# A change to a kernel

A Trainium2 kernel in raw Bass. Each change is traced through the code before it is run; then its result is given, and at the end why.

## The inputs

From the reference program:

~~~python
kernel_name = 'mk_vit_tower_d1_tok_img768_r4_ecd18a'
~~~

The reference program's inputs, by name, type and shape:

~~~text
x: float32 [2, 32, 128, 128]
L0_tok_conv_w: float32 [128, 32, 8, 8]
L0_tok_conv_b: float32 [128]
L0_tok_ln1_g: float32 [2, 128]
L0_tok_ln1_b: float32 [2, 128]
L0_tok_qkv_w: float32 [2, 128, 1536]
L0_tok_out_w: float32 [2, 512, 128]
L0_tok_out_b: float32 [2, 128]
L0_tok_ln2_g: float32 [2, 128]
L0_tok_ln2_b: float32 [2, 128]
L0_tok_ff1_w: float32 [2, 128, 512]
L0_tok_ff1_b: float32 [2, 512]
L0_tok_ff2_w: float32 [2, 512, 128]
L0_tok_ff2_b: float32 [2, 128]
L0_tok_lnf_g: float32 [128]
L0_tok_lnf_b: float32 [128]
L0_tok_head_w: float32 [128, 192]
L0_tok_head_b: float32 [192]
L0_attn_W_qkv: float32 [192, 576]
L0_attn_W_out: float32 [192, 192]
L0_attn_b_out: float32 [192]
L0_ffn_w_fc: float32 [768, 192]
L0_ffn_b_fc: float32 [768]
L0_ffn_w_proj: float32 [192, 768]
L0_ffn_b_proj: float32 [192]
L0_ffn_alpha_e: float32 [3]
L0_ffn_alpha_r: float32 [3]
~~~

## The kernel

This version passes the check below. Parts that the changes do not touch are left out, as marked.

~~~python
from contextlib import ExitStack
import numpy as np
import concourse.bass as bass
from concourse import mybir
F32 = mybir.dt.float32
F32R = mybir.dt.float32r
U8 = mybir.dt.uint8
ALU = mybir.AluOpType
ACT = mybir.ActivationFunctionType
AX_X = mybir.AxisListType.X
P = 128
IMAGES, LAYERS = 2, 2
CHANNELS, SIDE, PATCH = 32, 128, 8
TOKENS = (SIDE // PATCH) ** 2
TILES = TOKENS // P
D = 128
KCONV = CHANNELS * PATCH * PATCH // P
HEADS, DH = 8, 64
# ... lines 19 to 21 left out
FC = FF // P
E = 192
EC = 96
ECH = E // EC
REST = E - P
EP = P + 2 * REST
EPC = EP // P
# ... lines 29 to 36 left out
STEPS = IMAGES * LAYERS
V_ORDER = (0, 2, 1, 3, 4, 6, 5, 7)
# ... lines 39 to 43 left out
ROW, _at = {}, 0
for _name, _n in (("out_b", LAYERS * D), ("ff2_b", LAYERS * D), ("head_b", E), ("b_out", E), ("b_proj", E)):
    ROW[_name] = _at
    _at += _n
NROW = _at
# ... lines 49 to 59 left out
def build(nc, small, embed0, patches1, qkv_w, rest_w, rows, mix, fc_w, proj_w, head_w, aqkv_w, aout_w, out):
    with ExitStack() as ctx:
        def sb(name, shape, dt=F32):
            return ctx.enter_context(nc.sbuf_tensor(name, shape, dt))
        def sem(name):
            return ctx.enter_context(nc.semaphore(name))
        def sems(name):
            return [sem(f"{name}{i}") for i in range(IMAGES)]
        def per_image(name, shape):
            return [sb(f"{name}{i}", shape) for i in range(IMAGES)]
# ... lines 70 to 72 left out
        ident = small_sb[:, 0:P]
        headmask = small_sb[0:EC, P:P + EC]
        def col(name, n=0, parts=P):
            at = P + EC + COL[name][0] + n
            return small_sb[0:parts, at:at + 1]
# ... lines 78 to 88 left out
        aqkvw_parts = parts("aqkvw", [P, EPC, 3 * E])
        fcw_parts = parts("fcw", [P, EPC, HMAX])
        restw = [sb(f"restw{l}", [P, PAIRS * D + FF + FC * D]) for l in range(LAYERS)]
        rows_sb = sb("rows_sb", [P, NROW])
        mix_sb = sb("mix_sb", [P, NMIX, MIX], U8)
        conv_b = small_sb[:, CONV_B_AT:NSMALL]
        projw_raw = sb("projw_raw", [P, HC, E])
        headw = sb("headw", [P, E])
        aoutw = sb("aoutw", [EC, ECH, E])
        ones = sb("ones", [P, E])
        minus_half = sb("minus_half", [P, TILES])
        table_in = sb("table_in", [P, TILES])
        alpha = sb("alpha", [P, MIX])
        weighted = sb("weighted", [P, NMIX, MIX])
        coef = sb("coef", [P, NMIX])
        fc_mix = coef[:, FC_MIX:PROJ_MIX].rearrange("p (c s) -> p c s", c=EPC)
        proj_mix = coef[:, PROJ_MIX:BIAS_MIX].rearrange("p (c s) -> p c s", c=HC)
        bias_mix = coef[:, BIAS_MIX:NMIX]
        fcw = fcw_raw
# ... lines 108 to 113 stand in the diff
            return restw[l][:, PAIRS * D:PAIRS * D + FF]
        def ff2w(l, c):
            at = PAIRS * D + FF + c * D
            return restw[l][:, at:at + D]
        x = per_image("x", [P, TILES, D])
        xb = per_image("xb", [P, TILES, D])
        h = per_image("h", [P, TILES, E])
        hb = per_image("hb", [P, TILES, E])
# ... lines 122 to 128 stand in the diff
        yT3_end = [sb(f"yT3_end{i}", [P, TOKENS], F32R) for i in range(IMAGES)]
        nkmax = per_image("nkmax", [P, PAIRS])
        kexp = shared("kexp", [P, PAIRS, TOKENS])
        ksum = per_image("ksum", [P, PAIRS])
        rksum = per_image("rksum", [P, PAIRS])
        ktok = shared("ktok", [P, TILES, INNER])
        vtok = shared("vtok", [P, TILES, INNER])
        nqmax = per_image("nqmax", [P, TILES, HEADS])
        q = shared("q", [P, TILES, INNER])
        qsum = per_image("qsum", [P, TILES, HEADS])
        rqsum = per_image("rqsum", [P, TILES, HEADS])
# ... lines 140 to 144 left out
        hid = shared("hid", [P, FC, TOKENS])
# ... lines 146 to 158 left out
        bank = [ctx.enter_context(nc.psum_tensor(f"bank{i}", [P, 512], F32)) for i in range(8)]
        KB, QB, VB = bank[0:2], bank[2:4], bank[4:6]
        SB_, CB = bank[6], bank[7]
        EMB = [KB, [SB_, CB]]
        XB, WB = [VB[0], QB[1]], [VB[1], SB_]
        FF2, FF2_LAST = KB, VB
        HB = [KB[0], SB_]
        T3, T4 = [KB[1], KB[0]], [SB_, CB]
        FB = [[SB_, CB, KB[0]], [KB[0], KB[1], SB_]]
        loaded = {n: sem(f"loaded_{n}") for n in (
# ... lines 169 to 171 left out
        consts_set = sem("consts_set")
        eps_set = sem("eps_set")
        table_loaded = sem("table_loaded")
        mixing = sem("mixing")
        split_hi, split_lo = ({n: sem(f"{n}_{part}") for n in ("qkv0_q", "qkv0_k", "qkv0_v", "qkv1", "ff1_0", "ff1_1", "aqkv", "fc")}
                              for part in ("hi", "lo"))
        fc_mixed = sem("fc_mixed")
        mixed_weights = sem("mixed_weights")
        conv_done = sem("conv_done")
        x_ready = sems("x_ready")
        moments, rstd_ready, xn_ready, turned, tile0_ready, tile1_ready, norm_ready, yT_lo_ready = (
            sems(n) for n in ("moments", "rstd_ready", "xn_ready", "turned", "tile0_ready", "tile1_ready",
                              "norm_ready", "yT_lo_ready"))
        hi3_ready = [sem(f"hi3_ready{c}") for c in range(EPC)]
        end_zeroed = sem("end_zeroed")
# ... lines 187 to 190 left out
        nqmax_ready, qsub_ready, qexp_ready, qsum_ready, rqsum_ready = (
            sem(n) for n in ("nqmax_ready", "qsub_ready", "qexp_ready", "qsum_ready", "rqsum_ready"))
        def step(l, i):
            return IMAGES * l + i
        q_turned, qT_ready, ctx_done, ctxs_ready, cw_done, rksum_ready, cw_ready, cw1_ready, att_done = (
            sems(n) for n in ("q_turned", "qT_ready", "ctx_done", "ctxs_ready", "cw_done", "rksum_ready",
                              "cw_ready", "cw1_ready", "att_done"))
        x_mid, ff1_done, hid_ready, ff2_done, x_new = (
            sems(n) for n in ("x_mid", "ff1_done", "hid_ready", "ff2_done", "x_new"))
# ... lines 200 to 205 stand in the diff
        kv3_done, kv3_ready, z3_chain, qz3_ready = (
            sem(n) for n in ("kv3_done", "kv3_ready", "z3_chain", "qz3_ready"))
        ksum3_done = sem("ksum3_done")
        cw3_done, cw3_ready, qz3_turned, qzT3_ready, out3_done, fc_done, hid3_ready, proj_done = (
            sem(n) for n in ("cw3_done", "cw3_ready", "qz3_turned", "qzT3_ready", "out3_done", "fc_done",
                             "hid3_ready", "proj_done"))
        def LN1(l):
            return 2 * l
        def LN2(l):
            return 2 * l + 1
        LNF, LN3, LN4 = 2 * LAYERS, 2 * LAYERS + 1, 2 * LAYERS + 2
        TURNED = {LNF: 3 * LAYERS + 1, LN3: 3 * LAYERS + 3, LN4: 3 * LAYERS + 5}
        TURNED.update({LN1(l): 3 * l + 2 for l in range(LAYERS)})
# ... lines 219 to 226 stand in the diff
        THIRDS = {n: slice(j * INNER, (j + 1) * INNER) for j, n in enumerate("qkv")}
        block = ctx.enter_context(nc.Block())
        @block.sync
        def _(sp):
            for j in range(CONV_PIECES):
                at = slice(CONV_AT[j], CONV_AT[j + 1])
                sp.dma_start(embed_sb[:, at, :], embed0[:, at, :]).then_inc(loaded[f"embed{j}"], 16)
                if j == CONV_PIECES - 3:
                    sp.dma_start(small_sb[:], small).then_inc(loaded["small"], 16)
            def second(j):
                at = slice(SECOND_AT[j], SECOND_AT[j + 1])
                sp.dma_start(patches1_sb[:, at, :], patches1[:, at, :]).then_inc(loaded[f"second{j}"], 16)
            def qkv0(n):
                at = slice("qkv".index(n) * INNER, ("qkv".index(n) + 1) * INNER)
                sp.dma_start(qkvw[0][:, at], qkv_w[0][:, at]).then_inc(loaded[f"qkv0_{n}"], 16)
# ... lines 242 to 248 left out
            sp.dma_start(rows_sb[:], rows.to_broadcast([P, NROW])).then_inc(loaded["rows"], 16)
            sp.dma_start(restw[0][:], rest_w[0]).then_inc(loaded["rest0"], 16)
            sp.dma_start(qkvw[1][:], qkv_w[1]).then_inc(loaded["qkv1"], 16)
            sp.dma_start(mix_sb[:], mix).then_inc(loaded["mix"], 16)
            sp.dma_start(restw[1][:], rest_w[1]).then_inc(loaded["rest1"], 16)
            sp.dma_start(headw[:], head_w).then_inc(loaded["head"], 16)
            sp.dma_start(projw_raw[:], proj_w).then_inc(loaded["proj"], 16)
            sp.dma_start(aoutw[:], aout_w).then_inc(loaded["aout"], 16)
            sp.wait_ge(conv_done, IMAGES * TILES)
            sp.dma_start(aqkvw, aqkv_w).then_inc(loaded["aqkv"], 16)
            sp.dma_start(fcw_raw, fc_w).then_inc(loaded["fc"], 16)
# ... lines 260 to 265 left out
        def _(pe):
# ... lines 267 to 269 left out
            def weight_left(dst, which, left, right, chunks=1):
                w, y = PARTS[which]
                for n in range(chunks):
                    mm = nc.tensor.matmul(dst, left(w, n), right(y, n), **ends(which, n, chunks))
                return mm
            def weight_right(dst, which, left, right, chunks=1):
                w, y = PARTS[which]
                for n in range(chunks):
                    mm = nc.tensor.matmul(dst, left(y, n), right(w, n), **ends(which, n, chunks))
# ... lines 279 to 283 left out
            def conv(i, first=0, last=KCONV):
                for c in range(first, last):
                    if i == 0 and c in CONV_AT:
                        pe.wait_ge(loaded[f"embed{CONV_AT.index(c)}"], 16)
                    if i == 1 and c in SECOND_AT:
                        pe.wait_ge(loaded[f"second{SECOND_AT.index(c)}"], 16)
                    patches = embed_sb[:, c, D:] if i == 0 else patches1_sb[:, c, :]
                    for t in range(TILES):
                        mm = nc.tensor.matmul(EMB[i][t][:, 0:D], patches[:, t * P:(t + 1) * P], embed_sb[:, c, 0:D],
                                              start=(c == 0), stop=(c == KCONV - 1))
                        if c == KCONV - 1:
                            mm.then_inc(conv_done, 1)
            def turn_norm1(i, l, banks):
                for t in range(TILES):
                    pe.wait_ge(xn_ready[i], XN[LN1(l)] + t + 1)
                    nc.tensor.transpose(banks[t][:, t * P:(t + 1) * P], xn[i][:, t, 0:D], ident).then_inc(turned[i], 1)
            def turn_norm(i, n, dst):
                for t in range(TILES):
                    pe.wait_ge(xn_ready[i], XN[n] + t + 1)
# ... lines 303 to 312 stand in the diff
                return weight_left(KB[c // 2][:, (c % 2) * TOKENS:(c % 2 + 1) * TOKENS], which,
                                   lambda part, n: qkvw_parts[l][part][:, at:at + P],
                                   lambda part, n: (yT_hi, yT_lo)[part][i][:])
            def k_chunk(l, i, c):
                k_part(l, i, c, "high")
# ... lines 318 to 325 left out
            def turn_k(l, i):
                pe.wait_ge(kexp_ready[i], PAIRS * (l + 1))
                for t in range(TILES):
                    for c in range(PAIRS):
                        mm = nc.tensor.transpose(KB[t][:, c * P:(c + 1) * P], kexp[i][:, c, t * P:(t + 1) * P], ident)
                    mm.then_inc(k_turned[i], 1)
            def context(l, i, t):
                pe.wait_ge((vtok_even_ready, vtok_odd_ready)[t][i], l + 1)
                pe.wait_ge(ktok_ready[i], TILES * l + t + 1)
                for p in range(PAIRS):
                    for a in range(2):
                        head = V_ORDER[2 * p + a]
                        mm = nc.tensor.matmul(XB[t][a * DH:(a + 1) * DH, p * DH:(p + 1) * DH],
                                              vtok[i][:, t, (2 * p + a) * DH:(2 * p + a + 1) * DH],
                                              ktok[i][:, t, head * DH:(head + 1) * DH], start=True, stop=True)
                mm.then_inc(ctx_done[i], 1)
            def context_out(l, i):
                pe.wait_ge(loaded[f"rest{l}"], 16)
                pe.wait_ge(ctxs_ready[i], l + 1)
                for c in range(0, PAIRS, 2):
                    for a, b in ((0, 0), (1, 1), (0, 1), (1, 0)):
                        rows, p = slice(a * DH, (a + 1) * DH), c + b
                        mm = nc.tensor.matmul(WB[a][b * DH:(b + 1) * DH, (c // 2) * D:(c // 2 + 1) * D],
                                              ctxs[i][rows, p, :], outw(l, p)[rows, :], start=True, stop=True)
                mm.then_inc(cw_done[i], 1)
            def turn_q(l, i, t):
                pe.wait_ge(qn_ready[i], TILES * l + t + 1)
                for c in range(PAIRS):
                    mm = nc.tensor.transpose(QB[t][:, c * P:(c + 1) * P], qn[i][:, t, c * P:(c + 1) * P], ident)
                mm.then_inc(q_turned[i], 1)
            def attend(l, i, t):
                pe.wait_ge(qT_ready[i], TILES * l + t + 1)
                for k, c in enumerate((0, 2, 1, 3)):
# ... lines 359 to 362 left out
                    mm = nc.tensor.matmul(VB[t][:, 0:D], qT[i][:, t, c * P:(c + 1) * P],
                                          cw[i][:, c, :], start=(k == 0), stop=(k == PAIRS - 1))
                mm.then_inc(att_done[i], 1)
# ... lines 366 to 370 left out
            def ff1(l, i):
                pe.wait_ge(split_lo[f"ff1_{l}"], 1)
                pe.wait_ge(norm_ready[i], 2 * l + 1)
                ff1_part(l, i, 2, "high")
                ff1_part(l, i, 2, "weight_low")
                pe.wait_ge(norm_ready[i], 2 * l + 2)
                ff1_part(l, i, 0, "high")
                ff1_part(l, i, 0, "weight_low")
                pe.wait_ge(yT_lo_ready[i], LOW[LN2(l)])
# ... lines 380 to 387 left out
            def ff2(l, i, banks):
                for c, t in ((0, 0), (0, 1), (1, 1), (1, 0), (2, 0), (3, 0), (2, 1), (3, 1)):
                    pe.wait_ge(hid_ready[i], FC * l + c + 1)
                    mm = nc.tensor.matmul(banks[t][:, 0:D], hid[i][:, c, t * P:(t + 1) * P],
                                          ff2w(l, c), start=(c == 0), stop=(c == FC - 1))
                    if c == FC - 1:
                        mm.then_inc(ff2_done[i], 1)
            def head(i):
                pe.wait_ge(loaded["head"], 16)
                pe.wait_ge(norm_ready[i], 2 * LAYERS + 1)
# ... lines 398 to 404 stand in the diff
                return [(yT3_lo[i], 0, 0), (yT3_end[i], 0, 1), (yT3_end[i], 1, 1)]
            def product3(dst, i, which, tokens, weights, at, weight_is_left):
                order = parts3(i, which)
                for k, (y, part, c) in enumerate(order):
                    pair = (y[:, tokens], weights[part][:, c, at])
                    left, right = pair[::-1] if weight_is_left else pair
                    mm = nc.tensor.matmul(dst, left, right, start=(which == "high" and k == 0),
                                          stop=(which == "low" and k == len(order) - 1))
                return mm
# ... lines 414 to 417 left out
            def wait_norm3(i, n):
                pe.wait_ge(hi3_ready[0], hi3_count(i, n))
            def wait_norm3_low(i, n):
                pe.wait_ge(yT_lo_ready[i], LOW[n])
            def qk3(i):
                pe.wait_ge(split_lo["aqkv"], EPC)
                pe.wait_ge(end_zeroed, 2)
                wait_norm3(i, LN3)
                qk3_part(i, 0, "high")
                qk3_part(i, 1, "high")
                wait_norm3_low(i, LN3)
                for t in range(TILES):
                    qk3_part(i, t, "low").then_inc(qk3_done, 1)
            def k3_over_tokens(i):
                pe.wait_ge(qk3_ready, TILES * i + TILES)
                for t in range(TILES):
                    mm = nc.tensor.matmul(KB[1][:, 0:E], ones[:, 0:P], ktok[i][:, t, E:2 * E],
                                          start=(t == 0), stop=(t == TILES - 1))
                mm.then_inc(ksum3_done, 1)
            def context3(i):
                pe.wait_ge(v3_ready, TILES * i + TILES)
                for c in range(ECH):
                    for t in range(TILES):
                        mm = nc.tensor.matmul(KB[0][0:EC, c * EC:(c + 1) * EC], v3[i][:, t, c * EC:(c + 1) * EC],
                                              ktok[i][:, t, E + c * EC:E + (c + 1) * EC],
                                              start=(t == 0), stop=(t == TILES - 1))
                mm.then_inc(kv3_done, 1)
            def context_out3(i):
                pe.wait_ge(loaded["aout"], 16)
                pe.wait_ge(kv3_ready, i + 1)
                for c in range(ECH):
                    mm = nc.tensor.matmul(VB[0][0:EC, c * E:(c + 1) * E], kv3[i][:, c, :], aoutw[:, c, :],
                                          start=True, stop=True)
                mm.then_inc(cw3_done, 1)
            def turn_q3(i):
                pe.wait_ge(qz3_ready, i + 1)
                for t in range(TILES):
                    for c in range(ECH):
                        at = c * TOKENS + t * P
                        mm = nc.tensor.transpose(QB[0][0:EC, at:at + P], qz3[i][:, t, c * EC:(c + 1) * EC], ident)
                mm.then_inc(qz3_turned, 1)
            def attend3(i):
                pe.wait_ge(cw3_ready, i + 1)
                pe.wait_ge(qzT3_ready, i + 1)
                for t in range(TILES):
                    for c in range(ECH):
                        mm = nc.tensor.matmul(VB[1][:, t * E:(t + 1) * E], qzT3[i][:, c, t * P:(t + 1) * P],
# ... lines 465 to 472 left out
            def proj3(i, c, tiles=range(TILES)):
                pe.wait_ge(hid3_ready, HC * i + c + 1)
                for t in tiles:
                    mm = nc.tensor.matmul(QB[t][:, 0:E], hid3[i][:, c, t * P:(t + 1) * P],
# ... lines 477 to 485 left out
            for s in range(STEPS):
# ... lines 487 to 537 left out
                turn_q(l, i, 0)
                if s == 0:
                    pe.wait_ge(x_ready[1], TILES)
                context_out(l, i)
                turn_q(l, i, 1)
# ... lines 543 to 550 stand in the diff
            turn_norm3(0, LN3, T3)
            ff2(1, 1, FF2_LAST)
            qk3(0)
            turn_norm(1, LNF, CB)
            pe.wait_ge(x_new[1], TILES * LAYERS)
# ... lines 556 to 558 left out
            head(1)
# ... lines 560 to 564 left out
            turn_norm3(1, LN3, T3)
# ... lines 566 to 569 left out
            pe.wait_ge(h2_ready[0], 1)
# ... lines 571 to 575 left out
            pe.wait_ge(split_lo["fc"], EPC)
            wait_norm3(0, LN4)
            wait_norm3_low(0, LN4)
# ... lines 579 to 593 left out
            wait_norm3(1, LN4)
            for hc in (0, 2):
                fc3_part(1, hc, "high")
            wait_norm3_low(1, LN4)
# ... lines 598 to 611 left out
        def _(dve):
            def add_moments(i, n, src, t, width, ready, count):
                dve.wait_ge(ready, count)
                if n in (LN1(0), LN3):
                    dve.wait_ge(eps_set, 2 * IMAGES * TILES)
                nc.vector.bn_stats(stats[width][i][:, t, 0:6], src[:, t, 0:width]).then_inc(moments[i], 1)
            def close_moments(i, n, t, width, count):
                dve.wait_ge(moments[i], 2 * TILES * n + count)
                nc.vector.bn_aggr(mv[i][:, t, :], stats[width][i][:, t, :]).then_inc(moments[i], 1)
            def norm_stats(i, n, src, width, ready, count, per_tile):
                for t in range(TILES):
                    add_moments(i, n, src, t, width, ready, count + t * per_tile)
                for t in range(TILES):
                    close_moments(i, n, t, width, t + 1)
            def norm_apply(i, n, src, width):
                dve.wait_ge(rstd_ready[i], n + 1)
# ... lines 628 to 636 stand in the diff
                nc.vector.tensor_scalar(yT_hi[i][:, 0:P], bankof[:, 0:P], g, b, ALU.mult, ALU.add).then_inc(tile0_ready[i], 1)
                nc.vector.tensor_scalar(yT[i][:, 0:P], bankof[:, 0:P], g, b, ALU.mult, ALU.add).then_inc(tile0_ready[i], 1)
            def norm1_low(i, l):
                dve.wait_ge(tile0_ready[i], 2 * l + 2)
                dve.wait_ge(tile1_ready[i], 2 * l + 2)
                nc.vector.tensor_tensor(yT_lo[i][:], yT[i][:], yT_hi[i][:].bitcast(F32),
                                        ALU.subtract).then_inc(yT_lo_ready[i], 1)
            def norm2_low(i, l):
                dve.wait_ge(norm_ready[i], 2 * l + 2)
                nc.vector.tensor_tensor(yT_lo[i][:], yT[i][:], yT_hi[i][:].bitcast(F32),
# ... lines 647 to 661 stand in the diff
            def x_from_conv(i, t):
                dve.wait_ge(loaded["small"], 16)
                dve.wait_ge(conv_done, TILES * i + t + 1)
                nc.vector.tensor_tensor(x[i][:, t, :], EMB[i][t][:, 0:D], conv_b, ALU.add).then_inc(x_ready[i], 1)
            def mix_alpha():
                dve.wait_ge(loaded["small"], 16)
                e, r = small_sb[:, ALPHA_AT:ALPHA_AT + len(EMBED)], small_sb[:, ALPHA_AT + len(EMBED):CONV_B_AT]
                shape = [P, len(EMBED), len(RATIO)]
                nc.vector.tensor_tensor(alpha[:].rearrange("p (i j) -> p i j", i=len(EMBED)),
                                        e.unsqueeze(2).to_broadcast(shape), r.unsqueeze(1).to_broadcast(shape),
                                        ALU.mult).then_inc(mixing, 1)
            def mix_masks():
                dve.wait_ge(mixing, 1)
                dve.wait_ge(loaded["mix"], 16)
                nc.vector.tensor_tensor(weighted[:], mix_sb[:], alpha[:].unsqueeze(1).to_broadcast([P, NMIX, MIX]),
                                        ALU.mult).then_inc(mixing, 1)
            def mix_sum():
                dve.wait_ge(mixing, 2)
                nc.vector.tensor_reduce(coef[:], weighted[:], AX_X, ALU.add).then_inc(mixing, 1)
# ... lines 681 to 689 left out
            def q_shift(l, i, t):
                dve.wait_ge(nqmax_ready, TILES * step(l, i) + t + 1)
                nc.vector.tensor_tensor(q[i][:, t, :].rearrange("p (h d) -> p h d", h=HEADS),
                                        QB[t][:].rearrange("p (h d) -> p h d", h=HEADS),
                                        nqmax[i][:, t, :].unsqueeze(2).to_broadcast([P, HEADS, DH]),
                                        ALU.add).then_inc(qsub_ready, 1)
            def q_sum(l, i, t):
                dve.wait_ge(qexp_ready, TILES * step(l, i) + t + 1)
                nc.vector.tensor_reduce(qsum[i][:, t, :], q[i][:, t, :].rearrange("p (h d) -> p h d", h=HEADS),
                                        AX_X, ALU.add).then_inc(qsum_ready, 1)
# ... lines 700 to 702 left out
            def k_to_sbuf(l, i, t):
                dve.wait_ge(k_turned[i], TILES * l + t + 1)
                nc.vector.tensor_copy(ktok[i][:, t, :], KB[t][:]).then_inc(ktok_ready[i], 1)
            def v_to_sbuf(l, i, t):
                dve.wait_ge(v_done[i], TILES * l + t + 1)
                nc.vector.tensor_scalar(vtok[i][:, t, :], VB[t][:], DH ** -0.5, None, ALU.mult).then_inc(vtok_odd_ready[i], 1)
# ... lines 709 to 714 left out
            def context_blocks(l, i):
                dve.wait_ge(ctx_done[i], TILES * (l + 1))
                dve.wait_ge(ctx_part_ready[i], l + 1)
                nc.vector.tensor_tensor(ctxs[i][:].rearrange("p c d -> p (c d)"), XB[1][:, 0:PAIRS * DH],
                                        ctx_part[i][:], ALU.add).then_inc(ctxs_ready[i], 1)
            def context_scaled(l, i, c):
                dve.wait_ge(cw_done[i], l + 1)
                dve.wait_ge(rksum_ready[i], l + 1)
                nc.vector.tensor_scalar(cw[i][:, c, :], WB[c % 2][:, (c // 2) * D:(c // 2 + 1) * D], rksum[i][:, c:c + 1],
                                        None, ALU.mult).then_inc(cw1_ready[i], 1)
            def add_attention(l, i, t):
                if t == 0:
                    dve.wait_ge(xb_ready[i], 2 * l + 1)
                dve.wait_ge(att_done[i], TILES * l + t + 1)
                nc.vector.tensor_tensor(x[i][:, t, :], VB[t][:, 0:D], xb[i][:, t, :], ALU.add).then_inc(x_mid[i], 1)
            def add_ff(l, i, t, banks):
                if t == 0:
# ... lines 732 to 744 stand in the diff
                                        ALU.min).then_inc(qk3m_ready, 1)
            def phi3_sum(i, t):
                dve.wait_ge(qk3e_ready, TILES * i + t + 1)
                nc.vector.scalar_tensor_tensor(out=qk3[i][:, t, :], in0=QB[t][:, 0:2 * E], scalar=0.0,
                                               in1=qk3e[i][:, t, :], op0=ALU.max, op1=ALU.add).then_inc(qk3_ready, 1)
            def q3_times_k_sum(i):
                dve.wait_ge(ksum3_done, i + 1)
                nc.vector.scalar_tensor_tensor(out=qks3[i], in0=KB[1][:, 0:E].unsqueeze(1).to_broadcast([P, TILES, E]),
                                               scalar=1.0, in1=qk3[i][:, :, 0:E], op0=ALU.add,
                                               op1=ALU.mult).then_inc(z3_chain, 1)
            def k3_denominator(i):
                dve.wait_ge(z3_chain, 4 * i + 1)
                nc.vector.tensor_reduce(den3[i][:],
                                        qks3[i].rearrange("p t (h d) -> p t h d", d=D3),
                                        AX_X, ALU.add).then_inc(z3_chain, 1)
            def k3_guard(i):
                dve.wait_ge(z3_chain, 4 * i + 2)
                nc.vector.tensor_scalar(den3[i][:], den3[i][:], EPS_Z, None, ALU.add).then_inc(z3_chain, 1)
# ... lines 763 to 765 left out
            def z3_apply(i):
                dve.wait_ge(z3_chain, 4 * i + 4)
                nc.vector.tensor_tensor(qz3[i].rearrange("p t (h d) -> p t h d", d=D3), qk3_q(i),
                                        z3[i][:].unsqueeze(3).to_broadcast([P, TILES, H3, D3]), ALU.mult).then_inc(qz3_ready, 1)
            def qk3_q(i):
                return qk3[i][:, :, 0:E].rearrange("p t (h d) -> p t h d", d=D3)
            def kv3_masked(i):
                dve.wait_ge(kv3_done, i + 1)
                nc.vector.tensor_tensor(kv3[i][:], KB[0][0:EC, 0:ECH * EC].rearrange("p (c e) -> p c e", c=ECH),
                                        headmask.unsqueeze(1).to_broadcast([EC, ECH, EC]),
                                        ALU.mult).then_inc(kv3_ready, 1)
# ... lines 777 to 779 left out
            def q3_to_sbuf(i):
                dve.wait_ge(qz3_turned, i + 1)
                nc.vector.tensor_copy(qzT3[i][:].rearrange("p c t -> p (c t)"),
                                      QB[0][0:EC, 0:ECH * TOKENS]).then_inc(qzT3_ready, 1)
# ... lines 784 to 800 left out
            for w in (aqkvw_parts[1], fcw_parts[1]):
                nc.vector.memset(w[REST:P, 1, :].bitcast(F32), 0.0).then_inc(end_zeroed, 1)
# ... lines 803 to 811 left out
            for s in range(STEPS):
# ... lines 813 to 832 left out
                if s:
                    for t in range(TILES):
                        add_ff(lp, ip, t, FF2)
                        add_moments(ip, LN1(lp + 1), x[ip], t, D, x_new[ip], TILES * lp + t + 1)
                    for t in range(TILES):
                        close_moments(ip, LN1(lp + 1), t, D, t + 1)
                else:
                    for t in range(TILES):
                        x_from_conv(1, t)
# ... lines 842 to 848 stand in the diff
                if s < STEPS - 1:
                    norm1_tile0(1 - i, (s + 1) // 2, SB_)
                    norm1_low(1 - i, (s + 1) // 2)
                add_moments(i, LN2(l), x[i], 0, D, x_mid[i], TILES * l + 1)
                add_attention(l, i, 1)
# ... lines 854 to 862 stand in the diff
                norm3_high(0, LN3, c, T3[c])
            for c in range(EPC):
                norm3_low(0, LN3, c, T3[c])
# ... lines 866 to 881 stand in the diff
            norm_apply(1, LN3, h[1], E)
            norm3_high(1, LN3, 0, T3[0])
            for c in range(EPC):
                norm3_low(1, LN3, c, T3[c])
            add_attention3(0)
            norm_stats(0, LN4, h[0], E, h2_ready[0], 1, 0)
            for t in range(TILES):
                phi3_min(1, t)
            norm_apply(0, LN4, h[0], E)
            for t in range(TILES):
                phi3_sum(1, t)
            v3_to_sbuf(1, 1)
# ... lines 894 to 901 stand in the diff
            q3_to_sbuf(1)
            add_attention3(1)
            norm_stats(1, LN4, h[1], E, h2_ready[1], 1, 0)
            norm_apply(1, LN4, h[1], E)
            norm3_high(1, LN4, 0, T4[0])
            for c in range(EPC):
                norm3_low(1, LN4, c, T4[c])
# ... lines 909 to 911 left out
        def _(act):
            def load_table(func):
                nc.scalar.activation(table_in[:], minus_half[:], func).then_inc(table_loaded, 1)
            def norm1_tile1(i, l, bankof):
                g, b = col("ln1_g", l), col("ln1_b", l)
                at = slice(P, 2 * P)
                act.wait_ge(turned[i], TURNED[LN1(l)])
                nc.scalar.activation(yT_hi[i][:, at], bankof[:, at], ACT.Identity, bias=b, scale=g).then_inc(tile1_ready[i], 1)
                nc.scalar.activation(yT[i][:, at], bankof[:, at], ACT.Identity, bias=b, scale=g).then_inc(tile1_ready[i], 1)
            def norm2_high(i, l, bankof):
                act.wait_ge(turned[i], TURNED[LN2(l)])
                nc.scalar.activation(yT_hi[i][:], bankof[:, 0:TOKENS], ACT.Identity, bias=col("ln2_b", l),
                                     scale=col("ln2_g", l)).then_inc(norm_ready[i], 1)
            def norm2_full(i, l, bankof):
                act.wait_ge(turned[i], TURNED[LN2(l)])
                nc.scalar.activation(yT[i][:], bankof[:, 0:TOKENS], ACT.Identity, bias=col("ln2_b", l),
# ... lines 928 to 938 stand in the diff
                                     QB[0][0:EC, 0:ECH * TOKENS], ACT.Copy).then_inc(qzT3_ready, 1)
            def weight_high_part(name, raw, hi):
                nc.scalar.activation(hi, raw, ACT.Copy).then_inc(split_hi[name], 1)
            def k_exp(l, i):
                for c in (2, 3, 0, 1):
                    act.wait_ge(nkmax_ready[i], 2 * l + 2 - c // 2)
                    nc.scalar.activation(kexp[i][:, c, :], KB[c // 2][:, (c % 2) * TOKENS:(c % 2 + 1) * TOKENS],
                                         ACT.Exp, bias=nkmax[i][:, c:c + 1],
# ... lines 947 to 950 left out
            def v_to_sbuf(l, i, t):
                act.wait_ge(v_done[i], TILES * l + t + 1)
                nc.scalar.activation(vtok[i][:, t, :], VB[t][:], ACT.Copy, scale=DH ** -0.5).then_inc(vtok_even_ready[i], 1)
            def context_scaled(l, i, c):
# ... lines 955 to 958 left out
                nc.scalar.activation(cw[i][:, c, :], WB[c % 2][:, (c // 2) * D:(c // 2 + 1) * D], ACT.Copy,
                                     scale=rksum[i][:, c:c + 1]).then_inc(cw_ready[i], 1)
            def q_to_sbuf(l, i, t):
                act.wait_ge(q_turned[i], TILES * l + t + 1)
                nc.scalar.activation(qT[i][:, t, :], QB[t][:], ACT.Copy).then_inc(qT_ready[i], 1)
            def gelu(l, i):
                for c in range(FC):
                    act.wait_ge(ff1_done[i], 2 * l + c // 2 + 1)
                    src = (SB_ if c < 2 else CB)
                    nc.scalar.activation(hid[i][:, c, :], src[:, (c % 2) * TOKENS:(c % 2 + 1) * TOKENS], ACT.Gelu,
                                         bias=col("ff1_b", l * FC + c)).then_inc(hid_ready[i], 1)
# ... lines 970 to 972 left out
            def v3_to_sbuf(i, t):
                act.wait_ge(v3_done, TILES * i + t + 1)
                nc.scalar.activation(v3[i][:, t, :], VB[t][:, 0:E], ACT.Copy).then_inc(v3_ready, 1)
            def context3_to_sbuf(i):
                act.wait_ge(cw3_done, i + 1)
                nc.scalar.activation(cw3[i][:].rearrange("p c e -> p (c e)"), VB[0][0:EC, 0:ECH * E],
                                     ACT.Copy).then_inc(cw3_ready, 1)
            def gelu3(i):
                act.wait_ge(mixed_weights, 1)
                for hc in range(HC):
                    act.wait_ge(fc_done, HC // 2 * i + hc // 2 + 1)
                    src = FB[i][hc // 2]
                    nc.scalar.activation(hid3[i][:, hc, :], src[:, (hc % 2) * TOKENS:(hc % 2 + 1) * TOKENS],
                                         ACT.Gelu_apprx_tanh, bias=fcb[:, hc:hc + 1]).then_inc(hid3_ready, 1)
            act.wait_ge(consts_set, 2)
            load_table(ACT.Exp)
            for n in "qk":
                act.wait_ge(loaded[f"qkv0_{n}"], 16)
                weight_high_part(f"qkv0_{n}", qkvw[0][:, THIRDS[n]], qkvw_parts[0][0][:, THIRDS[n]])
            norm1_tile1(0, 0, VB[1])
            act.wait_ge(loaded["qkv0_v"], 16)
            weight_high_part("qkv0_v", qkvw[0][:, THIRDS["v"]], qkvw_parts[0][0][:, THIRDS["v"]])
            for s in range(STEPS):
# ... lines 996 to 998 left out
                if s == 0:
                    act.wait_ge(loaded["rest0"], 16)
# ... lines 1001 to 1007 left out
                if s == 0:
                    act.wait_ge(loaded["qkv1"], 16)
# ... lines 1010 to 1012 left out
                if s:
                    gelu(lp, ip)
                    if s < STEPS - 1:
# ... lines 1016 to 1020 left out
                if s < STEPS - 1:
                    norm1_tile1(1 - i, (s + 1) // 2, CB)
                if s == 1:
                    act.wait_ge(loaded["rest1"], 16)
                    weight_high_part("ff1_1", ff1w_all(1), ff1w_parts[1][0][:])
# ... lines 1026 to 1035 stand in the diff
            load_table(ACT.Exp)
            phi3_exp(0, 0)
            normf(1, CB)
            phi3_exp(0, 1)
            for t in range(TILES):
# ... lines 1041 to 1043 left out
            norm3_high(1, LN3, 1, T3[1])
# ... lines 1045 to 1047 left out
            for c in range(EPC):
                norm3_high(0, LN4, c, T4[c])
# ... lines 1050 to 1052 left out
            norm3_high(1, LN4, 1, T4[1])
            gelu3(1)
        @block.gpsimd
        def _(pool):
            def rsqrt(i, n):
# ... lines 1058 to 1064 stand in the diff
                                        ALU.subtract).then_inc(yT_lo_ready[i], 1)
            def add_bias(i, name, l, ready, count):
                pool.wait_ge(loaded["rows"], 16)
                pool.wait_ge(ready, count)
                at = ROW[name] + l * D
                nc.gpsimd.tensor_tensor(xb[i][:], x[i][:], rows_sb[:, at:at + D].unsqueeze(1).to_broadcast([P, TILES, D]),
                                        ALU.add).then_inc(xb_ready[i], 1)
            def normalise_q(l, i, t):
                pool.wait_ge(rqsum_ready, TILES * step(l, i) + t + 1)
                nc.gpsimd.tensor_tensor(qn[i][:, t, :].rearrange("p (h d) -> p h d", h=HEADS),
# ... lines 1075 to 1082 stand in the diff
                pool.wait_ge(mixing, 3)
                pool.wait_ge(loaded["rows"], 16)
                b_fc = small_sb[:, P + EC + COL["b_fc"][0]:P + EC + COL["b_fc"][0] + HC]
                nc.gpsimd.tensor_tensor(fcb[:], proj_mix[:, :, ESEG], b_fc, ALU.mult)
                b_proj = rows_sb[:, ROW["b_proj"]:ROW["b_proj"] + E].rearrange("p (s n) -> p s n", n=SEG)
                nc.gpsimd.tensor_tensor(projb[:].rearrange("p (s n) -> p s n", n=SEG), b_proj,
                                        bias_mix.unsqueeze(2).to_broadcast([P, ESEG, SEG]),
                                        ALU.mult).then_inc(mixed_weights, 1)
            def mix_fc(c):
                pool.wait_ge(mixing, 3)
                pool.wait_ge(loaded["fc"], 16)
                view = fcw[:, c, :].rearrange("p (s n) -> p s n", n=SEG)
                nc.gpsimd.tensor_tensor(view, view, fc_mix[:, c, :].unsqueeze(2).to_broadcast([P, HSEG, SEG]),
                                        ALU.mult).then_inc(fc_mixed, 1)
            def mix_proj(first, last):
                pool.wait_ge(loaded["proj"], 16)
                for c in range(first, last):
                    view = projw[:, c, :].rearrange("p (s n) -> p s n", n=SEG)
                    part = nc.gpsimd.tensor_tensor(view, view,
                                                   proj_mix[:, c, 0:ESEG].unsqueeze(2).to_broadcast([P, ESEG, SEG]),
# ... lines 1103 to 1105 left out
            def weight_low_part(name, n, raw, hi, lo):
                pool.wait_ge(split_hi[name], n)
                nc.gpsimd.tensor_tensor(lo, raw, hi.bitcast(F32), ALU.subtract).then_inc(split_lo[name], 1)
# ... lines 1109 to 1113 left out
            def aqkv_low_part(c):
                rows = slice(0, (P, REST)[c])
                weight_low_part("aqkv", 1, aqkvw[rows, c, :], aqkvw_parts[0][rows, c, :], aqkvw_parts[1][rows, c, :])
            def fc_low_part(c):
                rows = slice(0, (P, REST)[c])
                weight_low_part("fc", c + 1, fcw[rows, c, :], fcw_parts[0][rows, c, :], fcw_parts[1][rows, c, :])
            b_out = rows_sb[:, ROW["b_out"]:ROW["b_out"] + E]
            pool.wait_ge(loaded["small"], 16)
# ... lines 1122 to 1127 left out
            for s in range(STEPS):
# ... lines 1129 to 1156 left out
                rsqrt(1 - i, LN1((s + 1) // 2))
                after_norm(1 - i, LN1((s + 1) // 2))
            aqkv_low_part(1)
            rsqrt(1, LN2(1))
            after_norm(1, LN2(1))
            add_bias(1, "ff2_b", 1, x_mid[1], TILES * LAYERS)
            rsqrt(0, LN3)
            after_norm(0, LN3)
# ... lines 1165 to 1183 stand in the diff
    return np.concatenate([w, w[P:]])
def kernel(**inputs):
    import concourse.bacc as bacc
    from concourse.bass_utils import run_bass_kernel_spmd
    a = {k: np.asarray(v) for k, v in inputs.items()}
    T = "L0_tok_"
    g = SIDE // PATCH
    xt = a["x"].reshape(IMAGES, CHANNELS, g, PATCH, g, PATCH).transpose(0, 1, 3, 5, 2, 4)
    xt = xt.reshape(IMAGES, KCONV * P, TOKENS)
# ... lines 1193 to 1196 left out
    cols += [a[T + "ff1_b"].reshape(LAYERS * FC, P), a[T + "lnf_g"][None], a[T + "lnf_b"][None],
# ... lines 1198 to 1203 left out
    rows = np.concatenate([a[T + "out_b"].reshape(-1), a[T + "ff2_b"].reshape(-1), a[T + "head_b"],
# ... lines 1205 to 1236 left out
~~~

## The check

Each version is built for the chip and then run in the instruction-level simulator with its race detector on. The run must end, and the outputs must be finite and agree with the reference within bounds. A version can fail by a data race, a semaphore race, a deadlock, NaN or inf, wrong values, a read of memory that it has not written, or a refusal by the build. The simulator fills memory that was never written with NaN and refuses most reads of bytes that still belong to an earlier tile.

## Change 1, to the kernel above

~~~diff
--- before.py
+++ after.py
@@ -108,6 +108,7 @@
         projw = projw_raw
         fcb = sb("fcb", [P, HC])
         projb = sb("projb", [P, E])
+        headb = sb("headb", [P, E])
         def outw(l, p):
             return restw[l][:, p * D:(p + 1) * D]
         def ff1w_all(l):
@@ -122,7 +123,7 @@
         stats = {D: per_image("stats", [P, TILES, 9]), E: per_image("stats3_", [P, TILES, 9])}
         mv = per_image("mv", [P, TILES, 2])
         rstd = per_image("rstd", [P, TILES])
-        xn = per_image("xn", [P, TILES, EP])
+        xn = per_image("xn", [P, TILES, E])
         yT = per_image("yT", [P, TOKENS])
         yT_hi, yT_lo = (list(z) for z in zip(*(parts(f"yT{i}", [P, TOKENS]) for i in range(IMAGES))))
         yT3_hi, yT3_lo = (list(z) for z in zip(*(parts(f"yT3_{i}", [P, TOKENS]) for i in range(IMAGES))))
@@ -200,6 +201,7 @@
         ctx_part_ready = sems("ctx_part_ready")
         h_ready, hb_ready, h2_ready, outs_ready = (
             sems(n) for n in ("h_ready", "hb_ready", "h2_ready", "outs_ready"))
+        headb_done, headb_ready = sem("headb_done"), sem("headb_ready")
         stored = sem("stored")
         head_done, qk3_done, v3_done, qk3m_ready, qk3e_ready, qk3_ready, v3_ready = (
             sem(n) for n in ("head_done", "qk3_done", "v3_done", "qk3m_ready", "qk3e_ready", "qk3_ready", "v3_ready"))
@@ -219,8 +221,7 @@
         TURNED.update({LN2(l): 3 * l + 3 for l in range(LAYERS)})
         LOW = {LN3: 2 * LAYERS + 1, LN4: 2 * LAYERS + 2}
         LOW.update({n: n + 1 for n in range(2 * LAYERS)})
-        XN = {n: TILES * n for n in range(LN3 + 1)}
-        XN[LN4] = XN[LN3] + TILES * EPC
+        XN = {n: TILES * n for n in range(LN4 + 1)}
         HALVES = [SB_, CB]
         def hi3_count(i, n):
             return IMAGES * (n - LN3) + i + 1
@@ -303,10 +304,11 @@
                     mm = nc.tensor.transpose(dst[:, t * P:(t + 1) * P], xn[i][:, t, 0:D], ident)
                 mm.then_inc(turned[i], 1)
             def turn_norm3(i, n, banks):
-                pe.wait_ge(xn_ready[i], XN[n] + TILES * EPC)
                 for c in range(EPC):
+                    rows = (P, REST)[c]
                     for t in range(TILES):
-                        mm = nc.tensor.transpose(banks[c][:, t * P:(t + 1) * P], xn[i][:, t, c * P:(c + 1) * P], ident)
+                        pe.wait_ge(xn_ready[i], XN[n] + t + 1)
+                        mm = nc.tensor.transpose(banks[c][0:rows, t * P:(t + 1) * P], xn[i][:, t, c * P:c * P + rows], ident)
                     mm.then_inc(turned[i], 1)
             def k_part(l, i, c, which):
                 at = INNER + c * P
@@ -398,7 +400,11 @@
                 for t in range(TILES):
                     mm = nc.tensor.matmul(HB[i][:, t * E:(t + 1) * E], yT[i][:, t * P:(t + 1) * P], headw[:],
                                           start=True, stop=True)
-                mm.then_inc(head_done, 1)
+                    mm.then_inc(head_done, 1)
+            def offset_through_head():
+                pe.wait_ge(loaded["head"], 16)
+                offset = col("lnf_b").to_broadcast([P, P])
+                nc.tensor.matmul(KB[1][:, 0:E], offset, headw[:], start=True, stop=True).then_inc(headb_done, 1)
             def parts3(i, which):
                 if which == "high":
                     return [(yT3_hi[i], 0, 0), (yT3_hi[i], 1, 0)]
@@ -543,8 +549,10 @@
                 attend(l, i, 0)
                 if s < STEPS - 1:
                     turn_norm1(1 - i, (s + 1) // 2, HALVES)
+                else:
+                    turn_norm(0, LNF, CB)
                 attend(l, i, 1)
-            turn_norm(0, LNF, CB)
+            offset_through_head()
             head(0)
             turn_norm(1, LN2(1), QB[0])
             ff1(1, 1)
@@ -628,9 +636,16 @@
                 for t in range(TILES):
                     nc.vector.tensor_scalar(xn[i][:, t, 0:width], src[:, t, 0:width], mv[i][:, t, 0:1],
                                             rstd[i][:, t:t + 1], ALU.subtract, ALU.mult).then_inc(xn_ready[i], 1)
-                    if width == E:
-                        nc.vector.tensor_scalar(xn[i][:, t, E:EP], src[:, t, P:E], mv[i][:, t, 0:1],
-                                                rstd[i][:, t:t + 1], ALU.subtract, ALU.mult).then_inc(xn_ready[i], 1)
+            def normf_centre(i):
+                for t in range(TILES):
+                    dve.wait_ge(moments[i], 2 * TILES * LNF + TILES + t + 1)
+                    nc.vector.tensor_scalar(xn[i][:, t, 0:D], x[i][:, t, :], mv[i][:, t, 0:1], None,
+                                            ALU.subtract).then_inc(xn_ready[i], 1)
+            def head_bias():
+                dve.wait_ge(headb_done, 1)
+                dve.wait_ge(loaded["rows"], 16)
+                nc.vector.tensor_tensor(headb[:], KB[1][:, 0:E], rows_sb[:, ROW["head_b"]:ROW["head_b"] + E],
+                                        ALU.add).then_inc(headb_ready, 1)
             def norm1_tile0(i, l, bankof):
                 g, b = col("ln1_g", l), col("ln1_b", l)
                 dve.wait_ge(turned[i], TURNED[LN1(l)] - 1)
@@ -647,15 +662,15 @@
                                         ALU.subtract).then_inc(yT_lo_ready[i], 1)
             def norm3_high(i, n, c, bankof):
                 dve.wait_ge(turned[i], TURNED[n] - EPC + c + 1)
-                nc.vector.tensor_copy((yT3_hi, yT3_end)[c][i][:], bankof[:, 0:TOKENS]).then_inc(hi3_ready[c], 1)
+                rows = (P, REST)[c]
+                nc.vector.tensor_copy((yT3_hi, yT3_end)[c][i][0:rows, :], bankof[0:rows, 0:TOKENS]).then_inc(hi3_ready[c], 1)
             def norm3_low(i, n, c, bankof):
                 dve.wait_ge(hi3_ready[c], hi3_count(i, n))
                 if c == 0:
                     nc.vector.tensor_tensor(yT3_lo[i][:], bankof[:, 0:TOKENS], yT3_hi[i][:].bitcast(F32), ALU.subtract)
                 else:
-                    end = yT3_end[i][REST:P, :]
-                    nc.vector.tensor_tensor(end, bankof[REST:P, 0:TOKENS], end.bitcast(F32),
-                                            ALU.subtract).then_inc(yT_lo_ready[i], 1)
+                    nc.vector.tensor_tensor(yT3_end[i][REST:P, :], bankof[0:REST, 0:TOKENS],
+                                            yT3_end[i][0:REST, :].bitcast(F32), ALU.subtract).then_inc(yT_lo_ready[i], 1)
             def weight_low_part(name, n, raw, hi, lo):
                 dve.wait_ge(split_hi[name], n)
                 nc.vector.tensor_tensor(lo, raw, hi.bitcast(F32), ALU.subtract).then_inc(split_lo[name], 1)
@@ -732,13 +747,12 @@
                     dve.wait_ge(xb_ready[i], 2 * l + 2)
                 dve.wait_ge(ff2_done[i], TILES * l + t + 1)
                 nc.vector.tensor_tensor(x[i][:, t, :], banks[t][:, 0:D], xb[i][:, t, :], ALU.add).then_inc(x_new[i], 1)
-            def bias_row(name):
-                return rows_sb[:, ROW[name]:ROW[name] + E].unsqueeze(1).to_broadcast([P, TILES, E])
-            def h_from_head(i):
-                dve.wait_ge(head_done, i + 1)
-                dve.wait_ge(loaded["rows"], 16)
-                nc.vector.tensor_tensor(h[i][:], HB[i][:, 0:TILES * E].rearrange("p (t e) -> p t e", t=TILES),
-                                        bias_row("head_b"), ALU.add).then_inc(h_ready[i], 1)
+            def h_from_head(i, t):
+                dve.wait_ge(headb_ready, 1)
+                dve.wait_ge(rstd_ready[i], LNF + 1)
+                dve.wait_ge(head_done, TILES * i + t + 1)
+                nc.vector.scalar_tensor_tensor(out=h[i][:, t, :], in0=HB[i][:, t * E:(t + 1) * E], scalar=rstd[i][:, t:t + 1],
+                                               in1=headb[:], op0=ALU.mult, op1=ALU.add).then_inc(h_ready[i], 1)
             def phi3_min(i, t):
                 dve.wait_ge(qk3_done, TILES * i + t + 1)
                 nc.vector.tensor_scalar(qk3m[i][:, t, :], QB[t][:, 0:2 * E], 0.0, None,
@@ -842,7 +856,10 @@
                     norm_stats(1, LN1(0), x[1], D, x_ready[1], 1, 1)
                     mix_masks()
                 context_scaled(l, i, 1)
-                norm_apply(1 - i, LN1((s + 1) // 2), x[1 - i], D)
+                if s < STEPS - 1:
+                    norm_apply(1 - i, LN1((s + 1) // 2), x[1 - i], D)
+                else:
+                    normf_centre(0)
                 if s == 0:
                     mix_sum()
                 add_attention(l, i, 0)
@@ -854,9 +871,11 @@
                 close_moments(i, LN2(l), 0, D, 1)
                 add_moments(i, LN2(l), x[i], 1, D, x_mid[i], TILES * l + 2)
                 close_moments(i, LN2(l), 1, D, 3)
+            head_bias()
             norm_apply(1, LN2(1), x[1], D)
-            h_from_head(0)
-            norm_stats(0, LN3, h[0], E, h_ready[0], 1, 0)
+            for t in range(TILES):
+                h_from_head(0, t)
+            norm_stats(0, LN3, h[0], E, h_ready[0], 1, 1)
             norm2_low(1, 1)
             norm_apply(0, LN3, h[0], E)
             for c in range(EPC):
@@ -866,16 +885,17 @@
             for t in range(TILES):
                 add_ff(1, 1, t, FF2_LAST)
             norm_stats(1, LNF, x[1], D, x_new[1], TILES + 1, 1)
+            normf_centre(1)
             phi3_min(0, 0)
-            norm_apply(1, LNF, x[1], D)
             phi3_min(0, 1)
             for t in range(TILES):
                 phi3_sum(0, t)
-            h_from_head(1)
+            for t in range(TILES):
+                h_from_head(1, t)
+            norm_stats(1, LN3, h[1], E, h_ready[1], 1, 1)
             q3_times_k_sum(0)
-            norm_stats(1, LN3, h[1], E, h_ready[1], 1, 0)
+            kv3_masked(0)
             k3_denominator(0)
-            kv3_masked(0)
             k3_guard(0)
             z3_from_denominator(0)
             z3_apply(0)
@@ -894,8 +914,8 @@
             for c in range(EPC):
                 norm3_low(0, LN4, c, T4[c])
             q3_times_k_sum(1)
+            kv3_masked(1)
             k3_denominator(1)
-            kv3_masked(1)
             k3_guard(1)
             z3_from_denominator(1)
             z3_apply(1)
@@ -928,11 +948,12 @@
                                      scale=col("ln2_g", l)).then_inc(norm_ready[i], 1)
             def normf(i, bankof):
                 act.wait_ge(turned[i], TURNED[LNF])
-                nc.scalar.activation(yT[i][:], bankof[:, 0:TOKENS], ACT.Identity, bias=col("lnf_b"),
-                                     scale=col("lnf_g")).then_inc(norm_ready[i], 1)
+                nc.scalar.activation(yT[i][:], bankof[:, 0:TOKENS], ACT.Copy, scale=col("lnf_g")).then_inc(norm_ready[i], 1)
             def norm3_high(i, n, c, bankof):
                 act.wait_ge(turned[i], TURNED[n] - EPC + c + 1)
-                nc.scalar.activation((yT3_hi, yT3_end)[c][i][:], bankof[:, 0:TOKENS], ACT.Copy).then_inc(hi3_ready[c], 1)
+                rows = (P, REST)[c]
+                nc.scalar.activation((yT3_hi, yT3_end)[c][i][0:rows, :], bankof[0:rows, 0:TOKENS],
+                                     ACT.Copy).then_inc(hi3_ready[c], 1)
             def q3_to_sbuf(i):
                 act.wait_ge(qz3_turned, i + 1)
                 nc.scalar.activation(qzT3[i][:].rearrange("p c t -> p (c t)"),
@@ -1026,10 +1047,11 @@
                 if s == 2:
                     act.wait_ge(loaded["aqkv"], 16)
                     weight_high_part("aqkv", aqkvw, aqkvw_parts[0][:])
+                if s == STEPS - 1:
+                    normf(0, CB)
                 if s >= 2:
                     act.wait_ge(fc_mixed, s - 1)
                     weight_high_part("fc", fcw[:, s - 2, :], fcw_parts[0][:, s - 2, :])
-            normf(0, CB)
             norm2_high(1, 1, QB[0])
             norm2_full(1, 1, QB[0])
             gelu(1, 1)
@@ -1058,7 +1080,7 @@
                 pool.wait_ge(moments[i], 2 * TILES * (n + 1))
                 nc.gpsimd.tensor_tensor(rstd[i][:], mv[i][:, :, 1], minus_half[:], ALU.pow).then_inc(rstd_ready[i], 1)
             def after_norm(i, n):
-                pool.wait_ge(xn_ready[i], XN[n] + TILES * (EPC if n >= LN3 else 1))
+                pool.wait_ge(xn_ready[i], XN[n] + TILES)
             def norm2_low(i, l):
                 pool.wait_ge(norm_ready[i], 2 * l + 2)
                 nc.gpsimd.tensor_tensor(yT_lo[i][:], yT[i][:], yT_hi[i][:].bitcast(F32),
@@ -1075,8 +1097,8 @@
                                         q[i][:, t, :].rearrange("p (h d) -> p h d", h=HEADS),
                                         rqsum[i][:, t, :].unsqueeze(2).to_broadcast([P, HEADS, DH]),
                                         ALU.mult).then_inc(qn_ready[i], 1)
-            def add_bias3(i, row, ready):
-                pool.wait_ge(ready, 1)
+            def add_bias3(i, row, ready, count):
+                pool.wait_ge(ready, count)
                 nc.gpsimd.tensor_tensor(hb[i][:], h[i][:], row.unsqueeze(1).to_broadcast([P, TILES, E]),
                                         ALU.add).then_inc(hb_ready[i], 1)
             def mix_biases():
@@ -1165,19 +1187,18 @@
             fc_low_part(0)
             fc_low_part(1)
             rsqrt(1, LNF)
-            after_norm(1, LNF)
-            add_bias3(0, b_out, h_ready[0])
+            add_bias3(0, b_out, h_ready[0], TILES)
             mix_biases()
             mix_proj(2, HC)
             rsqrt(1, LN3)
             after_norm(1, LN3)
-            add_bias3(1, b_out, h_ready[1])
+            add_bias3(1, b_out, h_ready[1], TILES)
             rsqrt(0, LN4)
             after_norm(0, LN4)
-            add_bias3(0, projb[:], h2_ready[0])
+            add_bias3(0, projb[:], h2_ready[0], 1)
             rsqrt(1, LN4)
             after_norm(1, LN4)
-            add_bias3(1, projb[:], h2_ready[1])
+            add_bias3(1, projb[:], h2_ready[1], 1)
 def _chunks(w, rows):
     return np.ascontiguousarray(w.reshape(w.shape[0] // rows, rows, w.shape[1]).transpose(1, 0, 2))
 def _ends_twice(w):
~~~

### Trace

1. Hunks in order.
- `headb` is added, and `xn` narrows from EP=256 to E=192 columns.
- Semaphores `headb_done` and `headb_ready` are added. `XN` becomes TILES per norm.
- `turn_norm3` waits per tile, and chunk 1 covers 64 rows.
- `head` increments `head_done` once per tile. `offset_through_head` writes KB[1].
- `turn_norm(0, LNF, CB)` moves before `attend(l, i, 1)` in the last step.
- `norm_apply` loses its second write. `normf_centre` and `head_bias` are new.
- `norm3_high` and `norm3_low` use 64-row ends.
- `h_from_head` becomes per tile and multiplies by `rstd`.
- The Vector queue is reordered: centring, `norm_stats(1, LN3)` and `kv3_masked` move earlier.
- `normf` drops its bias, and `normf(0)` moves into the loop.
- Pool: `after_norm` counts TILES, `after_norm(1, LNF)` goes, and `add_bias3` takes a count.

2. Do the `xn_ready` counts agree? Each norm now gives 2 increments, from `norm_apply` or `normf_centre`. XN[LNF]=8, XN[LN3]=10, XN[LN4]=12. `turn_norm3` waits 11 and 12 for LN3, then 13 and 14 for LN4; `after_norm` waits XN[n]+2. All are reachable and exact.

3. Is the folded mathematics right? `yT` holds g·(x−mean) transposed, and `head` multiplies it by `headw`. `offset_through_head` has every stationary column equal to lnf_b, so each KB[1] row is lnf_b·W. `headb` adds head_b. The last operation is HB·rstd+headb, with tokens on partitions matching `rstd[i][:, t:t + 1]`. The values match the old norm, gain, bias and head.

4. Does chunk 1 read unwritten bytes? The transpose writes rows 0:64 of `banks[1]`; `norm3_high` reads those into `yT3_end[0:64]`. `norm3_low` reads the same PSUM rows and `yT3_end[0:64]`, writing `[REST:P]` after `hi3_ready[1]`. Low products use all 128 rows only after `yT_lo_ready`. Both halves are then written. Only one tensor input is PSUM, and input starts at 0 with an output at 64 is a 32-aligned shift. Each row is covered.

5. Is `normf_centre(0)` ordered? It waits moments[0] ≥ 16+2+t+1, that is 19 and 20. LNF is n=4; stats make 18 and the two aggregates 19 and 20. The previous `xn[0]` reader, the LN2 transpose, lies behind ff1, ff2 and `add_ff`. The dropped `rstd` wait does not matter here, since `rstd` is no longer read by it.

6. Is KB[1] free for `offset_through_head`? FF2 of image 0 used KB, read by `add_ff`. PE has passed `turn_norm(0, LNF, CB)`, whose `xn_ready` follows centring, aggregate, stats and `x_new` of each tile. Both KB reads have ended. `small_sb` was loaded before conv results were biased, which is upstream of that same chain. Afterwards T3[0]=KB[1] is rewritten only after `xn_ready` of LN3, which follows `headb_ready` and `h_from_head`.

7. Is CB free for the earlier `turn_norm`? The previous step's `gelu(lp, ip)` read CB, and PE's ff2 waited on all its `hid_ready` counts. Later, ff1(1,1) rewrites CB after `head(0)` has waited norm_ready[0] ≥ 5, which `normf(0)` gives. `yT[0]` was last read by `norm2_low(0,1)`, which ff1(1,0) awaited. The move is covered.

8. Could the moved `normf(0)` cause a cycle? It needs turned[0] ≥ 7, from PE after `attend(1, 1, 0)`. That turn needs `normf_centre(0)`, queued after `context_scaled(1, 1, 1)`, whose `cw_done` PE gave earlier. No dependency of the printed part returns to `normf(0)`. Some Activation lines of the loop are left out.

9. Do `rstd` and `mv` survive? `rsqrt(0, LN3)` waits moments 24, after stats of `h`, after both `h_from_head` tiles read `rstd[0]`. `mv` is rewritten by the LN3 aggregate only after `h_from_head` waited `rstd_ready` ≥ 5. Image 1 has the same chain, so losing `after_norm(1, LNF)` opens nothing.

10. What does the per-tile `head_done` permit? `head` writes `HB[i][:, t * E:(t + 1) * E]`: columns 0:192 then 192:384, fp32, 1536 bytes, all in one 2 KiB bank, all 128 partitions. `mm.then_inc(head_done, 1)` now stands inside the loop. For i=0, `h_from_head(0, 0)` waits `head_done` ≥ 1, and reads KB[0] columns 0:192. Nothing holds the second matmul back: PE goes directly on to t=1, writing KB[0] columns 192:384.

11. Does another wait close it? For i=0 the remaining waits are `headb_ready`, given by Vector after the earlier PE product, and `rstd_ready[0]` ≥ 5, given by Pool from moments. The preceding `norm_apply(1, LN2(1))` needs only `rstd_ready[1]`. None follows head(0)'s second matmul. The bytes are disjoint, but the Trainium skill's PSUM page says two engines on one bank and quadrant collide even in disjoint columns, reads included, and that hardware does not arbitrate.

12. Image 1: `h_from_head(1, 0)` waits `head_done` ≥ 3 and reads SB_ 0:192 while PE may write SB_ 192:384. Preceding `phi3_sum(0, 1)` needs only `phi3_exp(0, 1)`, queued after `normf(1)`, and so can finish around the time of head(1). The old code had one increment after both tiles and one read. Elsewhere per-tile handoffs take separate banks, such as `banks[t]` in `turn_norm1` and QB[t].

13. The remaining reorder: q3_times_k_sum reads KB[1] and `kv3_masked(0)` reads KB[0], both still ahead of `norm_apply(1, LN3)`, whose `xn_ready` gates the T3 rewrite. `z3_chain` counts are unchanged. Space: `headb` adds 768 bytes and `xn` gives back 1024.

14. Counts, values and lifetimes hold. The one exposed place is the bank shared by the two head tiles: the first tile's read is unordered against the second tile's write. On the timeline of image 0 the read may come late, so an actual overlap is possible rather than certain; image 1 is tighter. The forecast is a PSUM bank conflict reported as a race, with a clean run remaining possible if the overlap is judged by bytes or by the simulated times only.

Verdict before the run: it fails with a data race (chance of passing: 42 in 100).

### Result

The version failed with a data race.

~~~text
PsumBankConflict: PSUM bank conflict (core 0): DVE READ(bank0) and the earlier PE WRITE(bank0) both use PSUM bank 0, partitions 0-31, and nothing orders them: the earlier instruction is PE instruction #436 and engine DVE is only synchronized with PE instructions through #435.
Prior Instruction I-676 :  PE Matmult out=[dt.float32@bank0_set+192:[[512, 128], [1, 192]]] in=[dt.float32@headw_set:[[192, 128], [1, 192]], dt.float32@yT0_set+128:[[256, 128], [1, 128]]] start_tensor_calc=True stop_tensor_calc=True tile_size=(128, 128) tile_position=(0, 0)  update:S[head_done]++1
Current Instruction I-1302 : DVE TensorScalarPtr wait:S[head_done]>=1 out=[dt.float32@h0_set:[[384, 128], [1, 192]]] in=[dt.float32@bank0_set:[[512, 128], [1, 192]], dt.float32@rstd0_set:[[2, 128], [1, 1]], dt.float32@headb_set:[[192, 128], [1, 192]]] op0=AluOpType.mult reverse0=False op1=AluOpType.add reverse1=False apply_transpose=False is_tensor_scalar_addr=False is_scalar_tensor_tensor=True is_tensor_tensor_scan=False negate_second_output=False  update:S[h_ready0]++1
~~~

## Trying a fix

Steps 10 to 12 found it: instruction #436 is the product into bank 0 from column 192, while `h_from_head(0, 0)` waits only `S[head_done]>=1`, synchronised through #435. Both tiles share `HB[i]`, so every read must wait for both products; the same wait covers image 1.

~~~diff
--- before.py
+++ after.py
@@ -751,5 +751,5 @@
                 dve.wait_ge(headb_ready, 1)
                 dve.wait_ge(rstd_ready[i], LNF + 1)
-                dve.wait_ge(head_done, TILES * i + t + 1)
+                dve.wait_ge(head_done, TILES * (i + 1))
                 nc.vector.scalar_tensor_tensor(out=h[i][:, t, :], in0=HB[i][:, t * E:(t + 1) * E], scalar=rstd[i][:, t:t + 1],
                                                in1=headb[:], op0=ALU.mult, op1=ALU.add).then_inc(h_ready[i], 1)
~~~

The counts become 2 for image 0 and 4 for image 1, exactly what `head` gives, so no Vector read of KB[0] or SB_ precedes the second product. PE needs nothing from `h_from_head` between the two products, so no cycle appears. Increments 3 and 4 follow those counted by the first wait. Rewrites of KB[0] still wait for LN3. The remaining risk is a second fault, hidden until now, in the reordered queues or left-out lines. Chance of passing: 85 in 100.

The patched version passed the check.

The run confirms that waiting for both products removes the reported conflict and that no second fault shows for these inputs; the patched version was not run on a chip. It cures the fault. It gives up reading tile 0 while the second product still writes, an overlap that the shared bank did not allow. The wait for t=1 is now already met. Raising `head_done` once after the loop in `head` would also serve, if `h_from_head` then waited for `i + 1`; with the patched count of `TILES * (i + 1)` it would never be released.

## Why change 1 failed

The rule that decides is the one that the Trainium skill's PSUM page states: accesses by two engines are kept apart by bank and quadrant, not by bytes. Before the change, the single increment after both matmuls protected these lines, since matmuls complete in program order.

A chip could be harmed too (not run): that page records a PE write overlapping a Vector read in one bank and quadrant as a `PSUM_COLLISION`, with wrong data read, disjoint columns included. It needs actual overlap in time.

The trace in hindsight. The forecast was right. Step 10 decided it, with step 11 finding no other wait that follows the second matmul.

Steps 6 to 8 rest partly on left-out loop lines for who last used KB and CB and for Activation's order.

The result settles the doubt in step 14 whether the check judges by bytes: it objects to the unordered use of one bank, though the columns differ. The same shape for image 1 in SB_, step 12, was not reported before the stop; the patched version's wait for `TILES * (i + 1)` closes it too.

To carry over. When a change splits one completion signal into one per tile, check whether the tiles share a PSUM bank and quadrant: unless another wait covers it, a reader on another engine released by the first tile then has nothing ordering it against the matmul that writes the next, even in other columns.
